# A change to a kernel

A Trainium2 kernel in raw Bass. Each change is traced through the code before it is run; then its result is given, and at the end why.

## The inputs

From the reference program:

~~~python
kernel_name = 'mk_early_fusion_d1_tok_img4096_r4_e81023'
~~~

The reference program's inputs, by name, type and shape:

~~~text
x: float32 [16, 128, 64, 2]
txt: float32 [16, 32, 1024]
L0_tok_log_dt: float32 [128]
L0_tok_B: float32 [128, 64, 2]
L0_tok_inv_A_real: float32 [128, 64]
L0_tok_A_imag: float32 [128, 64]
L0_attn_Wq: float32 [1024, 1024]
L0_attn_Wk: float32 [1024, 256]
L0_attn_Wv: float32 [1024, 256]
L0_attn_Wo: float32 [1024, 1024]
L0_ffn_weight: float32 [1024, 1024]
L0_ffn_bias: float32 [1024]
L0_ffn_gate_w: float32 [8, 1024]
L0_ffn_in_channel_scale: float32 [8, 1024]
L0_ffn_out_channel_scale: float32 [8, 1024]
~~~

## The kernel

This version passes the check below. Parts that the changes do not touch are left out, as marked.

~~~python
import concourse.bass as bass
from concourse import mybir
from contextlib import ExitStack
import numpy as np
F32 = mybir.dt.float32
F16 = mybir.dt.float16
BF16 = mybir.dt.bfloat16
I32 = mybir.dt.int32
ALU = mybir.AluOpType
ACT = mybir.ActivationFunctionType
AX = mybir.AxisListType
P = 128
HEADS = 128
CH = 16
MODES = 64
LEN = 1024
JL = 128
IH = LEN // JL
ROUND = 12582912.0
TURN = 6.283184
HC = 8
def s4d_block(nc, par_d, xr_d, xi_d, digit_d, phase_d, h_d):
    with ExitStack() as ctx:
        def sb(name, shape, dt=F32):
            return ctx.enter_context(nc.sbuf_tensor(name, shape, dt))
        def sem(name):
            return ctx.enter_context(nc.semaphore(name))
        par = sb("s4_par", [P, 5, HEADS])
        xr = sb("s4_xr", [P, HEADS, CH])
# ... lines 30 to 49 stand in the diff
        pang = g2[:, :, :, :, :].rearrange("p s h i c -> p (s h i c)").rearrange("p (a h i) -> p a h i", a=2, i=IH)
        hall = sb("s4_hall", [P, IH * CH, HEADS])
        ps = [[ctx.enter_context(nc.psum_tensor(f"s4_ps{s}{b}", [P, 4, P], F32)) for b in range(2)] for s in range(2)]
        loaded, loaded_x = sem("s4_loaded"), sem("s4_loaded_x")
        chain = sem("s4_chain")
# ... lines 55 to 72 stand in the diff
            sp.dma_start(digit[:, :], digit_d).then_inc(loaded, 16)
# ... lines 74 to 85 stand in the diff
            def link(ins):
                done[0] += 1
                ins.then_inc(chain, 1)
# ... lines 89 to 96 stand in the diff
                link(v.scalar_tensor_tensor(a, b, -0.693145751953125, a, ALU.mult, ALU.add))
                link(v.scalar_tensor_tensor(a, b, -1.42860682030941723e-6, a, ALU.mult, ALU.add))
                link(v.tensor_scalar(c, a, 1.0 / 5040, None, ALU.mult))
                for k in (720, 120, 24, 6, 2, 1):
# ... lines 101 to 115 stand in the diff
            link(v.tensor_scalar(turns[:, :], t[3], -1.0, None, ALU.mult))
            def fraction(out, y, shift):
                link(v.tensor_scalar(out, y, shift, ROUND, ALU.add, ALU.add))
                return v.scalar_tensor_tensor(out, out, ROUND, y, ALU.subtract, ALU.subtract)
            fraction(t[4], turns[:, :], 0.0).then_inc(trig_in, 1)
            fraction(t[5], turns[:, :], 0.25).then_inc(trig_in, 1)
            link(v.tensor_tensor(ptmp[:, 0, :, :], turns[:, :].unsqueeze(2).broadcast_to([P, HEADS, IH]),
# ... lines 123 to 130 stand in the diff
            dve.wait_ge(trig_out, 2)
            zr, zi, br, bi = t[8], t[9], par[:, 3, :], par[:, 4, :]
            link(v.tensor_tensor(zr, ez[:, :], t[5], ALU.mult))
            link(v.tensor_tensor(zi, ez[:, :], t[4], ALU.mult))
            link(v.tensor_scalar(zr, zr, 1.0, None, ALU.subtract))
            link(v.tensor_tensor(t[0], br, zr, ALU.mult))
            link(v.tensor_tensor(t[1], bi, zi, ALU.mult))
            link(v.tensor_tensor(t[10], t[0], t[1], ALU.subtract))
            link(v.tensor_tensor(t[0], br, zi, ALU.mult))
# ... lines 140 to 149 stand in the diff
            dve.wait_ge(trig_out, 4)
            dve.wait_ge(expo_out, 1)
            fr = t[8].unsqueeze(2).broadcast_to([P, HEADS, IH])
            fi = t[9].unsqueeze(2).broadcast_to([P, HEADS, IH])
            psin, pcos = pang[:, 0, :, :], pang[:, 1, :, :]
            link(v.tensor_tensor(psin, psin, pamp[:, :, :], ALU.mult))
            link(v.tensor_tensor(pcos, pcos, pamp[:, :, :], ALU.mult))
            a, b = ptmp[:, 0, :, :], ptmp[:, 1, :, :]
            link(v.tensor_tensor(a, pcos, fr, ALU.mult))
            link(v.tensor_tensor(b, psin, fi, ALU.mult))
            link(v.tensor_tensor(y1[0:MODES, :, :], a[0:MODES], b[0:MODES], ALU.subtract))
            link(v.tensor_tensor(y2[MODES:P, :, :], b[MODES:P], a[MODES:P], ALU.subtract))
            link(v.tensor_tensor(a, pcos, fi, ALU.mult))
            link(v.tensor_tensor(b, psin, fr, ALU.mult))
            link(v.tensor_tensor(a, a, b, ALU.add))
            link(v.tensor_scalar(y2[0:MODES, :, :], a[0:MODES], -1.0, None, ALU.mult))
# ... lines 166 to 205 stand in the diff
        def _(act):
# ... lines 207 to 241 stand in the diff
EPS = 1e-5
XS = 32.0
SHIFT = 4096.0
QKB = 5
A0, A1, BT = slice(0, 128), slice(128, 256), slice(256, 320)
FRONT = ["mean1", "var1", *(f"qk{j}{ab}" for j in (4, 0, 1, 2, 3) for ab in "ab"), "v01", "v2", "maxT"]
USES = ("atA00 atA01 atA10 atA11 atB o0 o1 mean1 o2 o3 o4 var1 o5 o6 o7 qk4a qk4b mean2 qk0a qk0b qk1a qk1b var2 "
# ... lines 249 to 252 left out
assert len(USES) % BANKS == 0
# ... lines 254 to 267 left out
def rest(nc, D, h_d, out_d):
    with ExitStack() as ctx:
        def sb(name, shape, dt=F32):
            return ctx.enter_context(nc.sbuf_tensor(name, shape, dt))
        def sem(name):
            return ctx.enter_context(nc.semaphore(name))
        wqk = sb("wqk", [P, 2, KB, QKB * 256], F16)
        wv = sb("wv", [P, 2, KB, 256], F16)
        wo = sb("wo", [P, 2, KB, DIM], F16)
        wf = sb("wf", [P, KB, DIM], F16)
        wg = sb("wg", [P, 2, KB, EXPERTS], F16)
        experts = sb("experts", [4 * EXPERTS, 2, DIM], F16)
        inv = sb("inv", [P, 8])
        fac = sb("fac", [P, 8])
        bias = sb("bias", [P, KB])
# ... lines 283 to 290 left out
        consts = sb("consts", [P, 8])
        weights_block(nc, D, locals())
        pairs_block(nc, D, h_d, out_d, locals())
def weights_block(nc, D, W):
    with ExitStack() as ctx:
        def sb(name, shape, dt=F32):
            return ctx.enter_context(nc.sbuf_tensor(name, shape, dt))
# ... lines 298 to 304 stand in the diff
        mx = sb("wl_largest", [P, 8])
        mxa = sb("wl_largest_all", [P, 8])
        scale = sb("scale", [P, 8])
        ehi = sb("ehi", [4 * EXPERTS, 2, DIM], F16)
# ... lines 309 to 324 stand in the diff
            sp.dma_start(emask[:, :], D["masks"]).then_inc(ld_c, 16)
# ... lines 326 to 337 stand in the diff
        def _(act):
            def hi(dst, src, k):
# ... lines 340 to 355 stand in the diff
            done = [0]
            def link(ins):
                done[0] += 1
                ins.then_inc(chain, 1)
                dve.wait_ge(chain, done[0])
            def largest(k, src, rows=slice(0, P)):
                return v.tensor_reduce(mx[rows, k:k + 1], src, AX.XY if len(src.shape) > 2 else AX.X, ALU.max, apply_absolute_value=True)
            def scales(cols):
                link(v.tensor_scalar(mxa[:, cols], mxa[:, cols], 1e-30, 1e30, ALU.max, ALU.min))
                link(v.tensor_scalar(inv[:, cols].bitcast(I32), mxa[:, cols].bitcast(I32), 0x7F800000, None, ALU.bitwise_and))
                v.tensor_scalar(scale[:, cols].bitcast(I32), inv[:, cols].bitcast(I32), -1.0, float(254 << 23), ALU.mult, ALU.add).then_inc(sc_ready, 1)
# ... lines 367 to 389 stand in the diff
            v.tensor_copy(W["identb"][:, :], emask[:, 0:P])
            v.tensor_copy(W["avg"][:, :], emask[:, P:2 * P])
# ... lines 392 to 403 stand in the diff
            for e in range(2):
# ... lines 405 to 418 stand in the diff
            pass
def pairs_block(nc, D, h_d, out_d, W):
    with ExitStack() as ctx:
        def sb(name, shape, dt=F32):
            return ctx.enter_context(nc.sbuf_tensor(name, shape, dt))
        def sem(name):
            return ctx.enter_context(nc.semaphore(name))
        wqk, wv, wo, wf, wg, experts, fac, bias = (W[n] for n in ("wqk", "wv", "wo", "wf", "wg", "experts", "fac", "bias"))
# ... lines 427 to 441 left out
        vv = sb("vv", [P, 2, 3, NKV, HD + 1], F16)
        att = sb("att", [P, 10, NKV, HD])
# ... lines 444 to 452 left out
        g1 = sb("g1_", [P, 3, 1])
# ... lines 454 to 457 left out
        sa = [ctx.enter_context(nc.psum_tensor(f"sa{b}", [P, 512], F32)) for b in range(3)]
        po = ctx.enter_context(nc.psum_tensor("po", [P, 512], F32))
        h_loaded, res_loaded, stored = sem("h_loaded"), sem("res_loaded"), sem("stored")
        stacked = [sem(f"stacked{j}") for j in range(QKB)]
        rows_loaded = sem("rows_loaded")
        pj_full = [sem(f"pj_full{b}") for b in range(BANKS)]
        pj_free = [sem(f"pj_free{b}") for b in range(BANKS)]
        sa_full = [sem(f"sa_full{b}") for b in range(3)]
        sa_free = [sem(f"sa_free{b}") for b in range(3)]
        po_full, po_free = sem("po_full"), sem("po_free")
        dchain, achain = {"front": sem("dchain_front"), "back": sem("dchain_back")}, {i: sem(f"achain{i}") for i in (1, 2)}
        init = sem("init")
        sum_ready, squared, rough, norm_ready, hi_made, x_ready = (
            {i: sem(f"{name}{i}") for i in (1, 2)} for name in ("sum_ready", "squared", "rough", "norm_ready", "hi_made", "x_ready"))
        rot_ready, rot_hi, rope_ready = sem("rot_ready"), sem("rot_hi"), sem("rope_ready")
        v_hi, qb_ready = sem("v_hi"), sem("qb_ready")
        split_hi, split_ready = ([sem(f"{name}{r}") for r in range(3)] for name in ("split_hi", "split_ready"))
        split_used = [sem("split_used0"), sem("split_used1"), po_full]
        at_hi = sem("at_hi")
        gexp_in, gexp_out, rout_ready = sem("gexp_in"), sem("gexp_out"), sem("rout_ready")
        y_hi, y_ready = sem("y_hi"), sem("y_ready")
        f_done = sem("f_done")
# ... lines 480 to 489 left out
        def steps(eng, program):
            program(Step(-1, back=False))
            with eng.Fori(0, NPAIR - 1) as p:
                program(Step(p))
            program(Step(NPAIR - 1, front=False))
        BB = [slice(256, 288), slice(288, 320)]
        AB = [A0, A1]
        @block.sync
        def _(sp):
            def step(s):
                p, q = s.p, s.q
                if s.front and s.back:
                    sp.wait_ge(y_ready, KB * p + CREDIT)
                if s.front:
                    sp.dma_start(xc[:, :, 0:256], h_d[q, :, :, :, :].rearrange("j i b h -> j i (b h)")).then_inc(h_loaded, 16)
                    sp.dma_start(xc[:, :, 256:320], D["txt"][q, :, :, :]).then_inc(h_loaded, 16)
                if s.back:
                    sp.wait_ge(stored, 16 * p + CREDIT)
                    sp.dma_start(h2[:, :, 0:256], h_d[p, :, :, :, :].rearrange("j i b h -> j i (b h)")).then_inc(res_loaded, 16)
                    sp.dma_start(h2[:, :, 256:320], D["txt"][p, :, :, :]).then_inc(res_loaded, 16)
                if s.front:
                    for n, j in enumerate((4, 0, 1, 2, 3)):
                        sp.wait_ge(rope_ready, QKB * q + n + 1)
                        parts = (0, 1, 0) if j == 4 else (0, 0, 1)
                        for g, hl in enumerate(parts):
                            for ab in range(2):
                                r = 32 * g + 16 * ab
                                dst = ks[r:r + 16, :, :] if j == 4 else qs[r:r + 16, 8 * j:8 * j + 8, :]
                                sp.dma_start(dst, rt[:, n % 2, ab, hl, :]).then_inc(stacked[n], 16)
                    read(sp, "maxT", s)
                    for hl in range(2):
                        sp.dma_start(qs[96 + hl:97 + hl, :, 0:256], mt[:, hl, 0:256]).then_inc(rows_loaded, 16)
                        for b in range(2):
                            sp.dma_start(qs[96 + hl:97 + hl, :, BB[b]].rearrange("p (k h) q -> p k h q", h=4),
                                         mt[0:NKV, hl, 256 + 128 * b:384 + 128 * b].rearrange("p (h q) -> p h q", h=4)).then_inc(rows_loaded, 16)
                if s.back:
                    sp.wait_ge(f_done, KB * (p + 1))
                    sp.dma_start(out_d[p, :, :, :], h2[:, :, :]).then_inc(stored, 16)
            steps(sp, step)
            sp.wait_ge(stored, 16 * NPAIR + CREDIT)
        @block.tensor
        def _(pe):
# ... lines 532 to 536 left out
            def split_product(out, w_hi, w_lo, x, cols=slice(0, T)):
                for k in range(KB):
                    mm(out, w_hi(k), x[:, 0, k, cols], start=(k == 0), stop=False)
                    mm(out, w_hi(k), x[:, 1, k, cols], start=False, stop=False)
                    last = mm(out, w_lo(k), x[:, 0, k, cols], start=False, stop=(k == KB - 1))
                return last
# ... lines 543 to 547 left out
            def step(s):
                p, q = s.p, s.q
                def scores(kv):
                    for b in range(2):
                        pe.wait_ge(sa_free[b], 16 * p + 8 + kv + CREDIT)
                        s_ = sa[b][:, :].rearrange("p (h q) -> p h q", h=4)
                        mm(s_, identb[:, :], maskK[:, 0:P].unsqueeze(1).broadcast_to([P, 4, P]), start=True, stop=False, skip_group_check=True)
                        mm(s_, ks[0:98, kv, AB[b]], qs[0:98, 4 * kv:4 * kv + 4, AB[b]],
# ... lines 556 to 560 left out
                    s_ = sa[2][:, 256:512].rearrange("p (b h q) -> p b h q", b=2, h=4)
                    mm(s_, identb[:, :], maskK[:, P:].rearrange("p (b q) -> p b q", b=2).unsqueeze(2).broadcast_to([P, 2, 4, 32]),
                       start=True, stop=False, skip_group_check=True)
                    mm(s_, ks[0:98, kv, 192:320], qs[0:98, 4 * kv:4 * kv + 4, BT].rearrange("p h (b q) -> p b h q", b=2),
                       start=False, stop=True, skip_group_check=True).then_inc(sa_full[2], 1)
                def values(kv):
                    pe.wait_ge(po_free, NKV * p + kv + CREDIT)
                    o = po[:, 0:330].rearrange("p (n d) -> p n d", n=10)
                    def weighted(n, terms):
                        for i, (sl, c, t) in enumerate(terms):
                            c = slice(c, c + 128)
                            mm(o[:, n, :], ph[:, 0, sl, c], vv[:, 0, t, kv, :], start=(i == 0), stop=False)
                            mm(o[:, n, :], ph[:, 0, sl, c], vv[:, 1, t, kv, :], start=False, stop=False)
                            last = mm(o[:, n, :], ph[:, 1, sl, c], vv[:, 0, t, kv, :], start=False, stop=(i == len(terms) - 1))
                        return last
                    for b in range(2):
                        pe.wait_ge(split_ready[b], NKV * p + kv + 1)
                        for h in range(4):
                            last = weighted(4 * b + h, [(b, 128 * h, b)])
                        last.then_inc(split_used[b], 1)
                    pe.wait_ge(split_ready[2], NKV * p + kv + 1)
                    for b in range(2):
                        last = weighted(8 + b, [(2, 128 * b, b), (2, 256 + 128 * b, 2)])
                    last.then_inc(po_full, 1)
                def attention():
# ... lines 586 to 592 left out
                    for kh in range(2):
                        for b in range(2):
                            ps, f = bank(f"atA{kh}{b}", s)
                            for h in range(4):
                                last = nc.tensor.transpose(ps[:, 128 * h:128 * h + 128], att[:, 4 * b + h, 4 * kh:4 * kh + 4, :].rearrange("p k d -> p (k d)"), ident[:, :])
                            last.then_inc(f, 1)
                    ps, f = bank("atB", s)
                    for kh in range(2):
                        for b in range(2):
                            last = nc.tensor.transpose(ps[:, 256 * kh + 128 * b:256 * kh + 128 * b + 128], att[:, 8 + b, 4 * kh:4 * kh + 4, :].rearrange("p k d -> p (k d)"), ident[:, :])
                    last.then_inc(f, 1)
                    read(pe, "atB", s)
                def o_product(m):
                    ps, f = bank(f"o{m}", s)
                    c = slice(128 * m, 128 * m + 128)
                    split_product(ps[:, 0:T], lambda k: wo[:, 0, k, c], lambda k: wo[:, 1, k, c], x2).then_inc(f, 1)
                def qk_product(j):
                    for a in range(2):
                        ps, f = bank(f"qk{j}{'ab'[a]}", s)
                        c = slice(256 * j + 128 * a, 256 * j + 128 * a + 128)
                        split_product(ps[:, 0:T], lambda k: wqk[:, 0, k, c], lambda k: wqk[:, 1, k, c], x1).then_inc(f, 1)
                def v_product(t):
# ... lines 615 to 618 left out
                    cols = (A0, A1, slice(192, 320))[t]
                    o = ps[:, 256 * (t % 2):256 * (t % 2) + 256]
                    for k in range(KB):
                        mm(o, x1[:, 0, k, cols], wv[:, 0, k, :], start=(k == 0), stop=False)
                        mm(o, x1[:, 0, k, cols], wv[:, 1, k, :], start=False, stop=False)
                        last = mm(o, x1[:, 1, k, cols], wv[:, 0, k, :], start=False, stop=(k == KB - 1))
                    if t >= 1:
                        last.then_inc(f, 1)
                def maxima_scores(kv):
# ... lines 628 to 632 left out
                    for b in range(2):
# ... lines 634 to 636 left out
                        for h in range(4):
                            last = mm(s[:, h, :], qs[0:96, 4 * kv + h, AB[b]], ks[0:96, kv, AB[b]], start=False, stop=(h == 3), skip_group_check=True)
                        last.then_inc(sa_full[b], 1)
# ... lines 640 to 642 left out
                    for b in range(2):
                        texts = qb[0:96, b, 4 * kv:4 * kv + 4, :].rearrange("p h q -> p (h q)")
                        mm(s[:, b, 0:128], texts, ks[0:96, kv, AB[b]], start=True, stop=False, skip_group_check=True)
                        last = mm(s[:, b, 128:160], texts, ks[0:96, kv, BB[b]], start=False, stop=(b == 1), skip_group_check=True)
                    last.then_inc(sa_full[2], 1)
                def maxima_by_head():
# ... lines 649 to 653 left out
                    for b in range(2):
                        last = nc.tensor.transpose(ps[0:NKV, 256 + 128 * b:384 + 128 * b], mxb[:, b, :], ident[:, :])
                    last.then_inc(f, 1)
                def gate_logits():
                    pe.wait_ge(x_ready[2], p + 1)
                    ps, f = bank("gate", s)
                    for t, cols in enumerate((A0, A1, BT)):
                        n = 64 if t == 2 else P
                        o = ps[0:n, 8 * t:8 * t + 8]
                        for k in range(KB):
                            mm(o, x2[:, 0, k, cols], wg[:, 0, k, :], start=(k == 0), stop=False)
                            mm(o, x2[:, 0, k, cols], wg[:, 1, k, :], start=False, stop=False)
                            last = mm(o, x2[:, 1, k, cols], wg[:, 0, k, :], start=False, stop=(k == KB - 1))
                    last.then_inc(f, 1)
                def routing_by_expert():
# ... lines 669 to 671 left out
                    for t, cols in enumerate((A0, A1, BT)):
                        n = 64 if t == 2 else P
                        last = nc.tensor.transpose(pt[:, cols], rr[0:n, t, :, :].rearrange("p a e -> p (a e)"), ident16[0:n, 0:n])
                    last.then_inc(f, 1)
                    read(pe, "routT", s)
                def in_scale(m):
                    ps, f = bank(f"in{m}", s)
                    mm(ps[:, 0:T], experts[:, 0, 128 * m:128 * m + 128], rT[:, :], start=True, stop=True).then_inc(f, 1)
                def ffn_product(m):
                    c = slice(128 * m, 128 * m + 128)
                    ps, f = bank(f"os{m}", s)
                    mm(ps[:, 0:T], experts[:, 1, c], rT[:, :], start=True, stop=True).then_inc(f, 1)
                    ps, f = bank(f"f{m}", s)
                    if m == 0:
                        pe.wait_ge(y_ready, KB * (p + 1) + CREDIT)
                    for k in range(KB):
                        mm(ps[:, 0:T], wf[:, k, c], x2[:, 0, k, :], start=(k == 0), stop=False)
                        last = mm(ps[:, 0:T], wf[:, k, c], x2[:, 1, k, :], start=False, stop=(k == KB - 1))
                    last.then_inc(f, 1)
# ... lines 691 to 740 left out
        def _(act):
            A = nc.scalar.activation
            nc.scalar.preload_act_table_set("natural_log_exp_and_others")
            def step(s):
# ... lines 745 to 748 left out
                def rough_rstd(i, pair):
                    ps = full(act, f"var{i}", s)
                    A(rstd[:, :], ps[:, 0:T], ACT.Ln, bias=consts[:, 0:1]).then_inc(achain[i], 1)
                    act.wait_ge(achain[i], pair + 1)
                    A(rstd[:, :], rstd[:, :], ACT.Exp, scale=-0.5).then_inc(rough[i], 1)
# ... lines 754 to 763 left out
                def v_high(t):
                    ps = full(act, "v01" if t < 2 else "v2", s)
                    A(vv[:, 0, t, :, 0:HD], ps[:, 256 * (t % 2):256 * (t % 2) + 256].rearrange("p (k d) -> p k d", k=NKV),
                      ACT.Copy, scale=1.0 / XS).then_inc(v_hi, 1)
# ... lines 768 to 770 left out
                def attention():
                    for kv in range(NKV):
                        for r in range(3):
# ... lines 774 to 776 left out
                            A(pf[:, r, :], sa[r][:, :], ACT.Exp, scale=fac[:, 0:1]).then_inc(sa_free[r], 1)
# ... lines 778 to 807 left out
                if s.back:
                    act.wait_ge(gexp_in, p + 1)
                    A(gl[:, :, :], gl[:, :, :], ACT.Exp, scale=fac[:, 2:3]).then_inc(gexp_out, 1)
# ... lines 811 to 820 left out
                if s.back:
                    for m in range(KB):
# ... lines 823 to 825 left out
                        A(os_[:, m % 2, :], ps[:, 0:T], ACT.Copy, scale=fac[:, 3:4]).then_inc(free(f"os{m}"), 1)
            steps(act, step)
        @block.gpsimd
        def _(pool):
            g = nc.gpsimd
            for s in (*pj_free, *sa_free, po_free, stored, y_ready, *stacked):
                pool.sem_inc(s, CREDIT)
# ... lines 833 to 835 left out
            g.memset(vv[:, 0, :, :, HD:HD + 1], 1.0).then_inc(init, 1)
            with pool.Fori(0, NPAIR) as p:
                for kv in range(NKV):
                    pool.wait_ge(split_hi[2], NKV * p + kv + 1)
                    g.tensor_tensor(ph[:, 1, 2, :], pf[:, 2, :], ph[:, 0, 2, :], ALU.subtract).then_inc(split_ready[2], 1)
        @block.vector
        def _(dve):
# ... lines 843 to 845 left out
            def step(s):
# ... lines 847 to 871 left out
                def low(i, pair, x, dst):
# ... lines 873 to 894 left out
                def v_low(t):
                    ps = full(dve, "v01" if t < 2 else "v2", s)
                    dve.wait_ge(v_hi, 3 * q + (2 if t < 2 else 3))
                    lo = v.scalar_tensor_tensor(vv[:, 1, t, :, 0:HD], ps[:, 256 * (t % 2):256 * (t % 2) + 256].rearrange("p (k d) -> p k d", k=NKV),
# ... lines 899 to 907 left out
                def maxima_split():
# ... lines 909 to 912 left out
                    for rows, cols in areas:
                        lo = v.scalar_tensor_tensor(mt[0:rows, 1, cols], ps[0:rows, cols], -1.0 / SHIFT, mt[0:rows, 0, cols], ALU.mult, ALU.subtract)
# ... lines 915 to 920 left out
                def attention():
# ... lines 922 to 939 left out
                    for kh in range(2):
                        lo = v.tensor_tensor(x2[:, 1, 4 * kh:4 * kh + 4, BT].rearrange("p h (b q) -> p b h q", b=2),
# ... lines 942 to 1046 left out
def fusion_kernel(nc, D, out_d):
    h_d = nc.dram_tensor("tok_result", (NPAIR, P, IH, 2, HEADS), F32, kind="Internal").ap()
    s4d_block(nc, D["par"], D["xr"], D["xi"], D["digit"], D["phase"], h_d)
    rest(nc, D, h_d, out_d)
def kernel(x, txt, L0_tok_log_dt, L0_tok_B, L0_tok_inv_A_real, L0_tok_A_imag, L0_attn_Wq, L0_attn_Wk, L0_attn_Wv,
# ... lines 1052 to 1056 left out
    def blocks(w, rows=None):
# ... lines 1058 to 1061 left out
    wq, wk, wv, wo, wf, wb, wg, ics, ocs = (np.asarray(a) for a in (
# ... lines 1063 to 1065 left out
    arrays["par"] = np.stack([np.tile(log_dt, (P, 1)), twice(inv_a.T), twice(a_im.T), twice(B[..., 0].T), twice(B[..., 1].T)], 1)
# ... lines 1067 to 1070 left out
    cols = ((8 * j + h) * HD + 2 * i + a).reshape(-1)
# ... lines 1072 to 1080 left out
    arrays["digit"] = np.tile(np.concatenate([np.arange(JL), JL * np.arange(IH)]).astype(np.float32), (P, 1))
    phase = np.zeros((P, 4), np.float32)
# ... lines 1083 to 1086 left out
    ang = np.repeat(inv_freq, 8)[:, None] * pos[None]
# ... lines 1088 to 1102 left out
    feed, D = {}, {}
# ... lines 1104 to 1106 left out
        D[name] = nc.dram_tensor(f"in_{name}", value.shape, F32, kind="ExternalInput").ap()
# ... lines 1108 to 1114 left out
~~~

## The check

Each version is built for the chip and then run in the instruction-level simulator with its race detector on. The run must end, and the outputs must be finite and agree with the reference within bounds. A version can fail by a data race, a semaphore race, a deadlock, NaN or inf, wrong values, a read of memory that it has not written, or a refusal by the build. The simulator fills memory that was never written with NaN and refuses most reads of bytes that still belong to an earlier tile.

## Change 1, to the kernel above

~~~diff
--- before.py
+++ after.py
@@ -30,20 +30,19 @@
         xi = sb("s4_xi", [P, HEADS, CH])
         digit = sb("s4_digit", [P, JL + IH])
         phase = sb("s4_phase", [P, 4])
-        dt_ = sb("s4_dt", [P, HEADS])
-        ea = sb("s4_ea", [P, HEADS])
+        dtea = sb("s4_dtea", [P, 2, HEADS])
+        dt_, ea = dtea[:, 0, :], dtea[:, 1, :]
         decay = sb("s4_decay", [P, HEADS])
         turns = sb("s4_turns", [P, HEADS])
         ez = sb("s4_ez", [P, HEADS])
         small = sb("s4_small", [P, 12, HEADS])
-        smalli = sb("s4_smalli", [P, HEADS], I32)
+        smalli = sb("s4_smalli", [P, 2, HEADS], I32)
         pamp = sb("s4_pamp", [P, HEADS, IH])
         y1 = sb("s4_y1", [P, HEADS, IH])
         y2 = sb("s4_y2", [P, HEADS, IH])
         low = sb("s4_low", [P, HEADS, JL])
-        whole = sb("s4_whole", [P, HC, JL])
+        whole = sb("s4_whole", [P, 2, HC, JL])
         ang = sb("s4_ang", [P, 2, HC, JL])
-        lowp = sb("s4_lowp", [P, 2, HC, JL])
         g1 = sb("s4_g1", [P, 2, HC, IH, CH])
         g2 = sb("s4_g2", [P, 2, HC, IH, CH])
         ptmp = g1[:, :, :, :, :].rearrange("p s h i c -> p (s h i c)").rearrange("p (a h i) -> p a h i", a=2, i=IH)
@@ -55,18 +54,14 @@
         expo_in, expo_out = sem("s4_expo_in"), sem("s4_expo_out")
         low_amp = sem("s4_low_amp")
         trig_in, trig_out = sem("s4_trig_in"), sem("s4_trig_out")
-        chunk_step = sem("s4_chunk_step")
-        y_ready = sem("s4_y_ready")
-        ang_in, ang_out = sem("s4_ang_in"), sem("s4_ang_out")
-        gi_ready = sem("s4_gi_ready")
-        ps_full = [[sem(f"s4_ps_full{s}{b}") for b in range(2)] for s in range(2)]
-        ops_free = [ps_full[s][1] for s in range(2)]
-        copied = [sem("s4_copied_vector"), sem("s4_copied_scalar")]
+        y_ready, low_product = sem("s4_y_ready"), sem("s4_low_product")
+        whole_ready, ang_rounded, ang_in, ang_out = sem("s4_whole_ready"), sem("s4_ang_rounded"), sem("s4_ang_in"), sem("s4_ang_out")
+        gr_ready, gi_ready, g_ready, low_ready = sem("s4_gr_ready"), sem("s4_gi_ready"), sem("s4_g_ready"), sem("s4_low_ready")
+        multiplied, copied = sem("s4_multiplied"), sem("s4_copied")
         stored = sem("s4_stored")
         block = ctx.enter_context(nc.Block())
         NCHUNK = HEADS // HC
-        def copy_out(copy, q, s, b):
-            copy(hall[:, :, bass.ds(q * HC + 4 * b, 4)], ps[s][b][:, :, :].rearrange("p h c -> p c h")).then_inc(copied[b], 1)
+        FREE = 2
         @block.sync
         def _(sp):
             sp.dma_start(par[:, :, :], par_d).then_inc(loaded, 16)
@@ -74,12 +69,13 @@
             sp.dma_start(phase[:, :], phase_d).then_inc(loaded, 16)
             sp.dma_start(xr[:, :, :], xr_d).then_inc(loaded_x, 16)
             sp.dma_start(xi[:, :, :], xi_d).then_inc(loaded_x, 16)
-            sp.wait_ge(copied[0], NCHUNK + 1)
-            sp.wait_ge(copied[1], NCHUNK + 1)
-            for pr in range(CH // 2):
-                for b in range(2):
-                    sp.dma_start(h_d[pr, :, :, b, :], hall[:, 2 * pr + b:IH * CH:CH, :]).then_inc(stored, 16)
-            sp.wait_ge(stored, 16 * CH)
+            for half in range(2):
+                sp.wait_ge(copied, NCHUNK // 2 * (half + 1) + FREE)
+                heads = slice(HEADS // 2 * half, HEADS // 2 * (half + 1))
+                for pr in range(CH // 2):
+                    for b in range(2):
+                        sp.dma_start(h_d[pr, :, :, b, heads], hall[:, 2 * pr + b:IH * CH:CH, heads]).then_inc(stored, 16)
+            sp.wait_ge(stored, 2 * 16 * CH)
         @block.vector
         def _(dve):
             done = [0]
@@ -89,8 +85,8 @@
                 dve.wait_ge(chain, done[0])
             v = nc.vector
             t = [small[:, k, :] for k in range(12)]
-            def exact_exp(out, x):
-                a, b, c = t[0], t[1], t[2]
+            def exact_exp(out, x, n):
+                a, b, c = (small[:, n * k:n * k + n, :] for k in range(3))
                 link(v.tensor_scalar(a, x, 88.0, -87.0, ALU.min, ALU.max))
                 link(v.tensor_scalar(b, a, 1.4426950408889634, ROUND, ALU.mult, ALU.add))
                 link(v.tensor_scalar(b, b, ROUND, None, ALU.subtract))
@@ -101,15 +97,14 @@
                     link(v.scalar_tensor_tensor(c, c, 1.0 / k, a, ALU.add, ALU.mult))
                 link(v.tensor_scalar(c, c, 1.0, None, ALU.add))
                 link(v.tensor_scalar(b, b, 127.0, 8388608.0, ALU.add, ALU.mult))
-                link(v.tensor_copy(smalli[:, :], b))
-                link(v.tensor_tensor(out, c, smalli[:, :].bitcast(F32), ALU.mult))
+                link(v.tensor_copy(smalli[:, 0:n, :], b))
+                link(v.tensor_tensor(out, c, smalli[:, 0:n, :].bitcast(F32), ALU.mult))
             dve.wait_ge(loaded, 48)
-            exact_exp(dt_[:, :], par[:, 0, :])
-            exact_exp(ea[:, :], par[:, 1, :])
-            link(v.scalar_tensor_tensor(decay[:, :], ea[:, :], -1.0, dt_[:, :], ALU.mult, ALU.mult))
+            exact_exp(dtea[:, :, :], par[:, 0:2, :], 2)
+            link(v.scalar_tensor_tensor(decay[:, :], ea, -1.0, dt_, ALU.mult, ALU.mult))
             v.tensor_tensor(pamp[:, :, :], decay[:, :].unsqueeze(2).broadcast_to([P, HEADS, IH]),
                             digit[:, JL:].unsqueeze(1).broadcast_to([P, HEADS, IH]), ALU.mult).then_inc(expo_in, 1)
-            link(v.tensor_tensor(turns[:, :], par[:, 2, :], dt_[:, :], ALU.mult))
+            link(v.tensor_tensor(turns[:, :], par[:, 2, :], dt_, ALU.mult))
             link(v.tensor_scalar(turns[:, :], turns[:, :], float(1 / (2 * np.pi)), None, ALU.mult))
             link(v.tensor_scalar(t[3], turns[:, :], ROUND, None, ALU.add))
             link(v.scalar_tensor_tensor(t[3], t[3], ROUND, turns[:, :], ALU.subtract, ALU.subtract))
@@ -123,8 +118,8 @@
                                  digit[:, JL:].unsqueeze(1).broadcast_to([P, HEADS, IH]), ALU.mult))
             fraction(pang[:, 0, :, :], ptmp[:, 0, :, :], 0.0).then_inc(trig_in, 1)
             fraction(pang[:, 1, :, :], ptmp[:, 0, :, :], 0.25).then_inc(trig_in, 1)
-            exact_exp(ez[:, :], decay[:, :])
-            link(v.tensor_tensor(t[6], ea[:, :], ea[:, :], ALU.mult))
+            exact_exp(ez[:, :].unsqueeze(1), decay[:, :].unsqueeze(1), 1)
+            link(v.tensor_tensor(t[6], ea, ea, ALU.mult))
             link(v.tensor_tensor(t[7], par[:, 2, :], par[:, 2, :], ALU.mult))
             link(v.tensor_tensor(t[6], t[6], t[7], ALU.add))
             link(v.reciprocal(t[6], t[6]))
@@ -140,10 +135,10 @@
             link(v.tensor_tensor(t[1], bi, zr, ALU.mult))
             link(v.tensor_tensor(t[11], t[0], t[1], ALU.add))
             link(v.tensor_tensor(t[0], t[11], par[:, 2, :], ALU.mult))
-            link(v.tensor_tensor(t[1], t[10], ea[:, :], ALU.mult))
+            link(v.tensor_tensor(t[1], t[10], ea, ALU.mult))
             link(v.tensor_tensor(t[0], t[0], t[1], ALU.subtract))
             link(v.scalar_tensor_tensor(t[8], t[0], 2.0, t[6], ALU.mult, ALU.mult))
-            link(v.tensor_tensor(t[0], t[11], ea[:, :], ALU.mult))
+            link(v.tensor_tensor(t[0], t[11], ea, ALU.mult))
             link(v.tensor_tensor(t[1], t[10], par[:, 2, :], ALU.mult))
             link(v.tensor_tensor(t[0], t[0], t[1], ALU.add))
             link(v.scalar_tensor_tensor(t[9], t[0], -2.0, t[6], ALU.mult, ALU.mult))
@@ -166,40 +161,48 @@
             v.tensor_scalar(y1[MODES:P, :, :], a[MODES:P], -1.0, None, ALU.mult).then_inc(y_ready, 1)
             dve.wait_ge(y_ready, 1)
             dve.wait_ge(loaded_x, 32)
-            with dve.Fori(0, NCHUNK // 2) as it:
-                steps = [0]
-                def step(ins):
-                    steps[0] += 1
-                    ins.then_inc(chunk_step, 1)
-                    dve.wait_ge(chunk_step, 10 * it + steps[0])
+            def angle(q, s):
+                dve.wait_ge(whole_ready, q + 1)
+                dve.wait_ge(low_ready, q + 1)
+                v.tensor_scalar(ang[:, s], whole[:, s], phase[:, 0:1], ROUND, ALU.add, ALU.add).then_inc(ang_rounded, 1)
+                dve.wait_ge(ang_rounded, q + 1)
+                v.scalar_tensor_tensor(ang[:, s], ang[:, s], ROUND, whole[:, s], ALU.subtract, ALU.subtract).then_inc(ang_in, 1)
+            def operands(q, s):
+                hs = bass.ds(q * HC, HC)
+                dve.wait_ge(multiplied, q + 1)
+                v.tensor_tensor(g1[:, s], xr[:, hs, :].unsqueeze(2).broadcast_to([P, HC, IH, CH]),
+                                y1[:, hs, :].unsqueeze(3).broadcast_to([P, HC, IH, CH]), ALU.mult).then_inc(gr_ready, 1)
+                dve.wait_ge(gr_ready, q + 1)
+                dve.wait_ge(gi_ready, q + 1)
+                v.tensor_tensor(g1[:, s], g1[:, s], g2[:, s], ALU.add).then_inc(g_ready, 1)
+                dve.wait_ge(ang_out, q + 1)
+                v.tensor_tensor(low[:, hs, :], low[:, hs, :], ang[:, s], ALU.mult).then_inc(low_ready, 1)
+            angle(0, 0)
+            with dve.Fori(0, NCHUNK // 2 - 1) as it:
                 for s in range(2):
-                    q = 2 * it + s
-                    hs = bass.ds(q * HC, HC)
-                    step(v.tensor_tensor(whole[:, :, :], turns[:, hs].unsqueeze(2).broadcast_to([P, HC, JL]),
-                                         digit[:, 0:JL].unsqueeze(1).broadcast_to([P, HC, JL]), ALU.mult))
-                    step(v.tensor_scalar(ang[:, s], whole[:, :, :], phase[:, 0:1], ROUND, ALU.add, ALU.add))
-                    v.scalar_tensor_tensor(ang[:, s], ang[:, s], ROUND, whole[:, :, :], ALU.subtract, ALU.subtract).then_inc(ang_in, 1)
-                    dve.wait_ge(ops_free[s], it + 1)
-                    step(v.tensor_tensor(g1[:, s], xr[:, hs, :].unsqueeze(2).broadcast_to([P, HC, IH, CH]),
-                                         y1[:, hs, :].unsqueeze(3).broadcast_to([P, HC, IH, CH]), ALU.mult))
-                    dve.wait_ge(gi_ready, q + 1)
-                    step(v.tensor_tensor(g1[:, s], g1[:, s], g2[:, s], ALU.add))
-                    dve.wait_ge(ang_out, q + 1)
-                    step(v.tensor_tensor(lowp[:, s], low[:, hs, :], ang[:, s], ALU.mult))
-                    dve.wait_ge(ps_full[s][0], it + 1)
-                    copy_out(v.tensor_copy, q, s, 0)
-                assert steps[0] == 10
+                    angle(2 * it + s + 1, 1 - s)
+                    operands(2 * it + s, s)
+            angle(NCHUNK - 1, 1)
+            for s in range(2):
+                operands(NCHUNK - 2 + s, s)
         @block.gpsimd
         def _(pool):
-            for s in (*ops_free, *copied):
-                pool.sem_inc(s, 1)
+            for s in (ang_in, g_ready, low_ready, multiplied, copied):
+                pool.sem_inc(s, FREE)
+            pool.wait_ge(expo_in, 1)
+            half = slice(HEADS // 2, HEADS)
+            nc.gpsimd.tensor_tensor(low[:, half, :], decay[:, half].unsqueeze(2).broadcast_to([P, HEADS // 2, JL]),
+                                    digit[:, 0:JL].unsqueeze(1).broadcast_to([P, HEADS // 2, JL]), ALU.mult).then_inc(low_product, 1)
             pool.wait_ge(y_ready, 1)
             pool.wait_ge(loaded_x, 32)
             with pool.Fori(0, NCHUNK // 2) as it:
                 for s in range(2):
                     q = 2 * it + s
                     hs = bass.ds(q * HC, HC)
-                    pool.wait_ge(ops_free[s], it + 1)
+                    pool.wait_ge(ang_in, q + 1)
+                    nc.gpsimd.tensor_tensor(whole[:, s], turns[:, hs].unsqueeze(2).broadcast_to([P, HC, JL]),
+                                            digit[:, 0:JL].unsqueeze(1).broadcast_to([P, HC, JL]), ALU.mult).then_inc(whole_ready, 1)
+                    pool.wait_ge(g_ready, q + 1)
                     nc.gpsimd.tensor_tensor(g2[:, s], xi[:, hs, :].unsqueeze(2).broadcast_to([P, HC, IH, CH]),
                                             y2[:, hs, :].unsqueeze(3).broadcast_to([P, HC, IH, CH]), ALU.mult).then_inc(gi_ready, 1)
         @block.scalar
@@ -207,35 +210,48 @@
             s_ = nc.scalar
             act.wait_ge(expo_in, 1)
             s_.activation(pamp[:, :, :], pamp[:, :, :], ACT.Exp).then_inc(expo_out, 1)
-            with act.Fori(0, HEADS // 4) as it:
-                for k in range(4):
-                    s_.activation(low[:, bass.ds(4 * it + k, 1), :], digit[:, 0:JL].unsqueeze(1), ACT.Exp,
-                                  scale=decay[:, bass.ds(4 * it + k, 1)]).then_inc(low_amp, 1)
+            def low_amplitudes(first, heads):
+                with act.Fori(first // 4, (first + heads) // 4) as it:
+                    for k in range(4):
+                        s_.activation(low[:, bass.ds(4 * it + k, 1), :], digit[:, 0:JL].unsqueeze(1), ACT.Exp,
+                                      scale=decay[:, bass.ds(4 * it + k, 1)]).then_inc(low_amp, 1)
+            low_amplitudes(0, HEADS // 4)
             act.wait_ge(trig_in, 4)
             for k, tile in enumerate((small[:, 4, :], small[:, 5, :], pang[:, 0, :, :], pang[:, 1, :, :])):
                 if k % 2:
                     s_.activation(tile, tile, ACT.Sin, scale=-TURN, bias=phase[:, 3:4]).then_inc(trig_out, 1)
                 else:
                     s_.activation(tile, tile, ACT.Sin, scale=-TURN).then_inc(trig_out, 1)
-            with act.Fori(0, NCHUNK // 2) as it:
+            low_amplitudes(HEADS // 4, HEADS // 4)
+            act.wait_ge(low_product, 1)
+            s_.activation(low[:, HEADS // 2:, :], low[:, HEADS // 2:, :], ACT.Exp).then_inc(low_amp, 1)
+            def sines(q, s):
+                act.wait_ge(ang_in, q + 1 + FREE)
+                s_.activation(ang[:, s], ang[:, s], ACT.Sin, scale=-TURN, bias=phase[:, 1:2]).then_inc(ang_out, 1)
+            def copy_out(q, s):
+                act.wait_ge(multiplied, q + 1 + FREE)
+                for b in range(2):
+                    last = s_.copy(hall[:, :, bass.ds(q * HC + 4 * b, 4)], ps[s][b][:, :, :].rearrange("p h c -> p c h"))
+                last.then_inc(copied, 1)
+            sines(0, 0)
+            with act.Fori(0, NCHUNK // 2 - 1) as it:
                 for s in range(2):
-                    q = 2 * it + s
-                    act.wait_ge(ang_in, q + 1)
-                    s_.activation(ang[:, s], ang[:, s], ACT.Sin, scale=-TURN, bias=phase[:, 1:2]).then_inc(ang_out, 1)
-                    act.wait_ge(ps_full[s][1], it + 2)
-                    copy_out(s_.copy, q, s, 1)
+                    sines(2 * it + s + 1, 1 - s)
+                    copy_out(2 * it + s, s)
+            sines(NCHUNK - 1, 1)
+            for s in range(2):
+                copy_out(NCHUNK - 2 + s, s)
         @block.tensor
         def _(pe):
             with pe.Fori(0, NCHUNK // 2) as it:
                 for s in range(2):
                     q = 2 * it + s
-                    pe.wait_ge(chunk_step, 10 * it + 5 * s + 5)
-                    for b in range(2):
-                        pe.wait_ge(copied[b], q + 1)
-                        for k in range(4):
-                            last = nc.tensor.matmul(ps[s][b][:, k, :], lowp[:, s, 4 * b + k, :],
-                                                    g1[:, s, 4 * b + k].rearrange("p i c -> p (i c)"), start=True, stop=True)
-                        last.then_inc(ps_full[s][b], 1)
+                    pe.wait_ge(low_ready, q + 1 + FREE)
+                    pe.wait_ge(copied, q + 1)
+                    for k in range(HC):
+                        last = nc.tensor.matmul(ps[s][k // 4][:, k % 4, :], low[:, bass.ds(q * HC + k, 1), :].rearrange("p h j -> p (h j)"),
+                                                g1[:, s, k].rearrange("p i c -> p (i c)"), start=True, stop=True)
+                    last.then_inc(multiplied, 1)
 DIM, T, NPAIR, KB = 1024, 320, 8, 8
 NQ, NKV, HD = 32, 8, 32
 EXPERTS = 8
@@ -298,7 +314,8 @@
         def sem(name):
             return ctx.enter_context(nc.semaphore(name))
         raw = sb("raw", [P, KB, 1024])
-        raw2 = sb("raw2", [P, KB, 1024])
+        rawkv = sb("rawkv", [P, KB, 512])
+        rawo = sb("rawo", [P, KB, 1024])
         rawg = sb("rawg", [P, KB, EXPERTS])
         rawe = sb("rawe", [4 * EXPERTS, 2, DIM])
         emask = sb("emask", [P, 4 * P + 32 + 64])
@@ -309,16 +326,18 @@
         elo = sb("elo", [4 * EXPERTS, 2, DIM], F16)
         wqk, wv, wo, wf, wg, experts, inv, fac = (W[n] for n in ("wqk", "wv", "wo", "wf", "wg", "experts", "inv", "fac"))
         consts = W["consts"]
-        ld_c, ld_a, ld_b, ld_e = sem("wl_const"), sem("wl_raw"), sem("wl_raw2"), sem("wl_experts")
+        ld_c, ld_q, ld_kv, ld_o, ld_f, ld_e = (sem(f"wl_{name}") for name in ("const", "wq", "wkv", "wo", "wf", "experts"))
+        mxq = sb("wl_largest_q", [P, 2])
         chain, mx_ready, all_ready = sem("wl_chain"), sem("wl_mx"), sem("wl_all")
         sc_ready, hi_ready, lo_ready, sign_ready = sem("wl_scale"), sem("wl_hi"), sem("wl_lo"), sem("wl_sign")
         block = ctx.enter_context(nc.Block())
-        raw_t = {"q": (raw, 1024), "k": (raw2, 256), "v": (raw2, 256), "o": (raw, 1024)}
         @block.sync
         def _(sp):
-            sp.dma_start(raw[:, :, :], D["wq"]).then_inc(ld_a, 16)
-            sp.dma_start(raw2[:, :, 0:256], D["wk"]).then_inc(ld_b, 16)
-            sp.dma_start(raw2[:, :, 256:512], D["wv"]).then_inc(ld_b, 16)
+            for half in range(2):
+                blocks = slice(KB // 2 * half, KB // 2 * (half + 1))
+                sp.dma_start(raw[:, blocks, :], D["wq"][:, blocks, :]).then_inc(ld_q, 16)
+            sp.dma_start(rawkv[:, :, 0:256], D["wk"]).then_inc(ld_kv, 16)
+            sp.dma_start(rawkv[:, :, 256:512], D["wv"]).then_inc(ld_kv, 16)
             sp.dma_start(rawg[:, :, :], D["wg"]).then_inc(ld_e, 16)
             sp.dma_start(rawe[:, :, :], D["we"]).then_inc(ld_e, 16)
             sp.dma_start(consts[:, :], D["consts"]).then_inc(ld_e, 16)
@@ -326,12 +345,12 @@
             sp.dma_start(W["cosT"][:, :], D["cos"]).then_inc(ld_c, 16)
             sp.dma_start(W["sinT"][:, :], D["sin"]).then_inc(ld_c, 16)
             sp.dma_start(W["bias"][:, :], D["bias"]).then_inc(ld_c, 16)
-            sp.wait_ge(lo_ready, 3)
-            sp.dma_start(raw[:, :, :], D["wo"]).then_inc(ld_a, 16)
-            sp.dma_start(raw2[:, :, :], D["wf"]).then_inc(ld_b, 16)
+            sp.dma_start(rawo[:, :, :], D["wo"]).then_inc(ld_o, 16)
+            sp.wait_ge(lo_ready, 1)
+            sp.dma_start(raw[:, :, :], D["wf"]).then_inc(ld_f, 16)
         @block.gpsimd
         def _(pool):
-            for n, cols in ((1, slice(0, 3)), (2, slice(4, 7)), (3, slice(3, 4))):
+            for n, cols in ((1, slice(0, 1)), (2, slice(1, 3)), (3, slice(4, 7)), (4, slice(3, 4))):
                 pool.wait_ge(mx_ready, n)
                 nc.gpsimd.partition_all_reduce(mxa[:, cols], mx[:, cols], P, bass.bass_isa.ReduceOp.max).then_inc(all_ready, 1)
         @block.scalar
@@ -340,16 +359,17 @@
                 nc.scalar.activation(dst, src, ACT.Copy, scale=scale[:, k:k + 1]).then_inc(hi_ready, 1)
             act.wait_ge(sc_ready, 1)
             hi(wqk[:, 0, :, 0:1024], raw[:, :, :], 0)
-            hi(wqk[:, 0, :, 1024:1280], raw2[:, :, 0:256], 1)
-            hi(wv[:, 0], raw2[:, :, 256:512], 2)
             act.wait_ge(sc_ready, 2)
+            hi(wqk[:, 0, :, 1024:1280], rawkv[:, :, 0:256], 1)
+            hi(wv[:, 0], rawkv[:, :, 256:512], 2)
+            act.wait_ge(sc_ready, 3)
             hi(wg[:, 0], rawg[:, :, :], 4)
             for e in range(2):
                 nc.scalar.activation(ehi[:, e], rawe[:, e], ACT.Copy, scale=scale[0:32, 5 + e:6 + e]).then_inc(hi_ready, 1)
-            act.wait_ge(ld_b, 48)
-            nc.scalar.activation(wf[:, :, :], raw2[:, :, :], ACT.Sign).then_inc(sign_ready, 1)
-            act.wait_ge(sc_ready, 3)
-            hi(wo[:, 0], raw[:, :, :], 3)
+            act.wait_ge(sc_ready, 4)
+            hi(wo[:, 0], rawo[:, :, :], 3)
+            act.wait_ge(ld_f, 16)
+            nc.scalar.activation(wf[:, :, :], raw[:, :, :], ACT.Sign).then_inc(sign_ready, 1)
         @block.vector
         def _(dve):
             v = nc.vector
@@ -367,23 +387,21 @@
             def lo(dst, src, hi_, k, rows=slice(0, P)):
                 return v.scalar_tensor_tensor(dst, src, scale[rows, k:k + 1], hi_, ALU.mult, ALU.subtract)
             link(v.memset(mx[:, :], 0.0))
-            dve.wait_ge(ld_a, 16)
-            link(largest(0, raw[:, :, :]))
-            dve.wait_ge(ld_b, 32)
-            link(largest(1, raw2[:, :, 0:256]))
-            largest(2, raw2[:, :, 256:512]).then_inc(mx_ready, 1)
+            for half in range(2):
+                dve.wait_ge(ld_q, 16 * (half + 1))
+                link(v.tensor_reduce(mxq[:, half:half + 1], raw[:, KB // 2 * half:KB // 2 * (half + 1), :], AX.XY, ALU.max, apply_absolute_value=True))
+            v.tensor_reduce(mx[:, 0:1], mxq[:, :], AX.X, ALU.max).then_inc(mx_ready, 1)
+            dve.wait_ge(ld_kv, 32)
+            link(largest(1, rawkv[:, :, 0:256]))
+            largest(2, rawkv[:, :, 256:512]).then_inc(mx_ready, 1)
+            dve.wait_ge(all_ready, 1)
+            scales(slice(0, 1))
+            dve.wait_ge(all_ready, 2)
+            scales(slice(1, 3))
             dve.wait_ge(ld_e, 48)
             link(largest(4, rawg[:, :, :]))
             link(largest(5, rawe[:, 0], slice(0, 32)))
             largest(6, rawe[:, 1], slice(0, 32)).then_inc(mx_ready, 1)
-            dve.wait_ge(all_ready, 1)
-            scales(slice(0, 3))
-            dve.wait_ge(all_ready, 2)
-            scales(slice(4, 7))
-            dve.wait_ge(sc_ready, 2)
-            link(v.tensor_scalar(fac[:, 0:1], inv[:, 0:1], inv[:, 1:2], float(HD ** -0.5), ALU.mult, ALU.mult))
-            link(v.tensor_scalar(fac[:, 2:3], inv[:, 4:5], 1.0 / XS, None, ALU.mult))
-            link(v.tensor_scalar(fac[:, 3:4], inv[:, 5:6], inv[:, 6:7], 1.0 / XS, ALU.mult, ALU.mult))
             dve.wait_ge(ld_c, 64)
             v.tensor_copy(W["ident"][:, :], emask[:, 0:P])
             v.tensor_copy(W["ident16"][:, :], emask[:, 0:P])
@@ -392,12 +410,24 @@
             v.tensor_copy(W["maskA"][:, :], emask[:, 2 * P:3 * P])
             v.tensor_copy(W["maskB"][:, :], emask[:, 3 * P:3 * P + 32])
             v.tensor_copy(W["maskK"][:, :], emask[:, 3 * P + 32:])
+            dve.wait_ge(all_ready, 3)
+            scales(slice(4, 7))
+            dve.wait_ge(sc_ready, 3)
+            link(v.tensor_scalar(fac[:, 0:1], inv[:, 0:1], inv[:, 1:2], float(HD ** -0.5), ALU.mult, ALU.mult))
+            link(v.tensor_scalar(fac[:, 2:3], inv[:, 4:5], 1.0 / XS, None, ALU.mult))
+            link(v.tensor_scalar(fac[:, 3:4], inv[:, 5:6], inv[:, 6:7], 1.0 / XS, ALU.mult, ALU.mult))
             dve.wait_ge(hi_ready, 1)
             lo(wqk[:, 1, :, 0:1024], raw[:, :, :], wqk[:, 0, :, 0:1024], 0).then_inc(lo_ready, 1)
+            dve.wait_ge(ld_o, 16)
+            largest(3, rawo[:, :, :]).then_inc(mx_ready, 1)
             dve.wait_ge(hi_ready, 2)
-            lo(wqk[:, 1, :, 1024:1280], raw2[:, :, 0:256], wqk[:, 0, :, 1024:1280], 1).then_inc(lo_ready, 1)
+            lo(wqk[:, 1, :, 1024:1280], rawkv[:, :, 0:256], wqk[:, 0, :, 1024:1280], 1).then_inc(lo_ready, 1)
+            dve.wait_ge(all_ready, 4)
+            scales(slice(3, 4))
             dve.wait_ge(hi_ready, 3)
-            lo(wv[:, 1], raw2[:, :, 256:512], wv[:, 0], 2).then_inc(lo_ready, 1)
+            lo(wv[:, 1], rawkv[:, :, 256:512], wv[:, 0], 2).then_inc(lo_ready, 1)
+            dve.wait_ge(sc_ready, 4)
+            link(v.tensor_scalar(fac[:, 1:2], inv[:, 2:3], inv[:, 3:4], None, ALU.mult))
             dve.wait_ge(hi_ready, 4)
             link(lo(wg[:, 1], rawg[:, :, :], wg[:, 0], 4))
             dve.wait_ge(hi_ready, 6)
@@ -405,14 +435,8 @@
                 link(lo(elo[:, e], rawe[:, e], ehi[:, e], 5 + e, slice(0, 32)))
             link(v.tensor_scalar(elo[:, :, :], elo[:, :, :], consts[0:32, 2:3], None, ALU.mult))
             link(v.scalar_tensor_tensor(experts[:, :, :], ehi[:, :, :], consts[0:32, 1:2], elo[:, :, :], ALU.mult, ALU.add))
-            dve.wait_ge(ld_a, 32)
-            largest(3, raw[:, :, :]).then_inc(mx_ready, 1)
-            dve.wait_ge(all_ready, 3)
-            scales(slice(3, 4))
-            dve.wait_ge(sc_ready, 3)
-            link(v.tensor_scalar(fac[:, 1:2], inv[:, 2:3], inv[:, 3:4], None, ALU.mult))
             dve.wait_ge(hi_ready, 7)
-            link(lo(wo[:, 1], raw[:, :, :], wo[:, 0], 3))
+            link(lo(wo[:, 1], rawo[:, :, :], wo[:, 0], 3))
             dve.wait_ge(sign_ready, 1)
         @block.tensor
         def _(pe):
~~~

### Trace

1. The hunks, in order.
 - s4 buffers: `dtea` replaces `dt_`/`ea`; `smalli` and `whole` gain a dimension of 2; `lowp` goes.
 - s4 semaphores: replaced; `FREE = 2`.
 - s4 sync: `h_d` stored in two halves of heads, gated on `copied`.
 - `exact_exp`: takes `n`, slices `small` by n.
 - Users of `ea`/`dt_`: renamed.
 - DVE chunk loop: `angle`/`operands`, `low` scaled in place.
 - Pool: credits, the product in `low[:, 64:128]`, `whole`, `g2`.
 - ACT: `low_amplitudes` in parts, `sines`, `copy_out`.
 - PE: one loop of 8 matmuls over two banks.
 - Weights buffers: `raw2` becomes `rawkv` and `rawo`; `mxq` is new; load semaphores split.
 - Weights sync: `wq` in two DMAs, `wo` to `rawo`, `wf` to `raw`.
 - Weights pool, ACT, DVE: four scale groups instead of three, order moved.

2. `exact_exp(dtea, par[:, 0:2, :], 2)`: a = `small[0:2]`, b = `small[2:4]`, c = `small[4:6]`, shapes [P,2,128]. It ends, every step linked, before `t[3]`, `t[4]`, `t[5]` are written. The later n=1 call uses slots 0, 1, 2, while ACT may be taking sines of slots 4 and 5: disjoint. `smalli[:, 0:n, :]` is written before its bitcast is read. Closed.

3. Does the upper half of `low` have one ordered history? Pool writes heads 64..127 after `expo_in` 1; `decay` was linked before that increment. ACT waits `low_product` 1, then takes Exp in place. The loops cover `Fori(0, 8)` = heads 0..31 and `Fori(8, 16)` = heads 32..63. DVE first touches `low` in `operands(0)` after `ang_out` 1, and `sines(0, 0)` follows all of those ACT writes in ACT's strict FIFO. `low_amp` had no waiter before either. The amplitudes are closed by that chain.

4. Chunk credits on DVE and Pool. `low_ready` starts at 2. `angle(0)` wants 1, `angle(1)` wants 2, `angle(2)` wants 3, hence `operands(0)` finished. In the middle, `angle(8)` wants 9 = 2 + 7, hence operands 0..6. Last, `angle(15)` wants 16 = 2 + 14, hence operands 0..13. So each `ang` slot has been read before reuse.
 Pool writes `whole` for q=2 at `ang_in` 3, after `angle(0)`, and `g2` for q=2 at `g_ready` 3, after sum 0. Can a credit be confused with a real increment? The credits are issued by Pool before `whole_ready` 1, and DVE cannot make its first increment of `ang_in`, `g_ready` or `low_ready` without `whole_ready` 1. Ordered.

5. PE and ACT. PE waits `low_ready` q+3: 3 at q=0, 18 at q=15, meaning its own product is done. The preceding `g1` sum sits earlier on the same strict FIFO DVE queue. `copied` q+1 at q=2 is 3 = 2+1, so chunk 0 has left `ps[0]`. DVE overwrites `g1[:, 0]` for q=2 at `multiplied` 3, after PE chunk 0. ACT copies q at `multiplied` q+3, after all eight matmuls, so no bank of `ps[s]` is read while PE writes it. Each matmul writes 128 fp32 columns, four to a bank, each alone in its group.
 Cycle? DVE `operands(0)` needs Pool's `g2(0)` and ACT's `sines(0)`; PE needs DVE; ACT issues `sines(1)` before `copy_out(0)`, and DVE's `angle(1)` precedes `operands(0)`. Everything advances. Last trips: DVE `angle(15)`, operands 14 and 15; ACT `sines(15)`, copies 14 and 15. Counts match.

6. Store of `hall`: half 0 waits `copied` 8+2 = 10, chunks 0..7 = heads 0..63; half 1 waits 18, all 16. The final wait is 2·16·16 = 512 for 32 DMAs. Closed.

7. Space in the weights block, bytes per partition. Printed outer buffers: 40960 + 8192 + 32768 + 16384 + 256 + 4096 + 128 = 102784. Local ones: 32768 + 16384 + 32768 + 256 + 8192 + 2432 + 96 + 8192 + 8 = 101096. Sum 203880, against about 208 KiB, leaving about 8,900 for the constants in the lines left out. The copies printed into those (identities, masks, `cosT`, `sinT`) suggest some 5 to 6 KB, though their declarations are not shown. No refusal follows from the print.

8. Scale order. `mx_ready` 1: q; 2: k,v; 3: gate and experts; 4: o. Pool reduces columns 0, 1:3, 4:7, 3 in that order. `sc_ready` 1..4 matches ACT's waits, and `hi_ready` is q1, k2, v3, g4, e5, e6, o7, matching the DVE waits. `raw` is refilled with `wf` after `lo_ready` 1, which follows both maxima, ACT's `hi` and the DVE `lo`. `ld_f` has one DMA, `ld_o` one, `ld_kv` is waited for at its full 32, `ld_e` at 48, `ld_c` at 64.

9. Remaining: `ld_q`. Sync issues
 `sp.dma_start(raw[:, blocks, :], D["wq"][:, blocks, :]).then_inc(ld_q, 16)`
 twice, for blocks 0:4 and 4:8, with nothing between. DVE does
 `dve.wait_ge(ld_q, 16 * (half + 1))`, so 16 and then 32. Is 16 proof that blocks 0:4 are in? Both DMAs may be in flight. Each of 16 SDMA engines adds its own +1 as its share lands, and the Trainium skill's page "DMA: Bandwidth & Descriptors" states that completion is not FIFO per issuing engine, and that with two DMAs in flight on one semaphore an early wait can pass on the second's increments. For instance, 15 increments from the first half and 1 from the second give 16, while one engine's partitions of blocks 0:4 have not landed.

10. Does anything else order it? The reduce that follows,
 `v.tensor_reduce(mxq[:, half:half + 1], raw[:, KB // 2 * half:...`,
 reads blocks 0:4 immediately on that wait. The only earlier DVE wait is the memset's chain link, which says nothing of DMA. The second DMA is not held back by any wait on sync. Compare the removed code: `ld_a` reached 16 with a single DMA out, since the next one on it stood behind `lo_ready` 3; `ld_b` was waited for at 32 with two out. The intermediate threshold over two outstanding transfers is new, and it stays open.

11. Weighing. The pipelined s4 loop, the in-place `low` and the reordered scales all close. The `ld_q` wait of 16 can be met by increments of either DMA, on every build of this code, whatever the timing of one run. The missing order also leaves the read of `raw` unprotected, a data race as consequence, but the root is a wait that different increments can meet. The forecast is a semaphore race on `ld_q`; the main uncertainty is whether the detector regards two DMAs from one queue as finishing in order.

Verdict before the run: it fails with a semaphore race (chance of passing: 14 in 100).

### Result

The version was refused by the build.

~~~text
AssertionError: a register-held lhsT / LDWEIGHTS address is not supported with float32 operands
  line 1133, in kernel: fusion_kernel(nc, D, out_d)
  line 1073, in fusion_kernel: s4d_block(nc, D["par"], D["xr"], D["xi"], D["digit"], D["phase"], h_d)
  line 244, in s4d_block: @block.tensor
  line 252, in _: last = nc.tensor.matmul(ps[s][k // 4][:, k % 4, :], low[:, bass.ds(q * HC + k, 1), :].rearrange("p h j -> p (h j)"),
~~~

## Trying a fix

The build refuses a float32 `lhsT` at a register-held address; the message's line 252 is the matmul reading `low[:, bass.ds(q * HC + k, 1), :]`, where `q` comes from `Fori`. The change set this off by removing `lowp`, whose index `s` is a Python number. The product needs a fixed address. A new 8192-byte tile would bring the s4 buffers from 205360 to 213552 bytes a partition, above the about 212,800 available. `small` is dead once `y_ready` is set, so 16 slots of it hold both halves of `lowp` for 2048 more bytes. `operands(q, s)` already waits for PE chunk q-2 before the product. No other printed `lhsT` in the s4 block uses a register. Separately, step 9 found that `ld_q` at 16 can be met by either DMA; each half gets its own semaphore.

~~~diff
--- before.py
+++ after.py
@@ -36,5 +36,6 @@
         turns = sb("s4_turns", [P, HEADS])
         ez = sb("s4_ez", [P, HEADS])
-        small = sb("s4_small", [P, 12, HEADS])
+        small = sb("s4_small", [P, 16, HEADS])
+        lowp = small[:, :, :].rearrange("p (s h) j -> p s h j", s=2)
         smalli = sb("s4_smalli", [P, 2, HEADS], I32)
         pamp = sb("s4_pamp", [P, HEADS, IH])
@@ -177,5 +178,5 @@
                 v.tensor_tensor(g1[:, s], g1[:, s], g2[:, s], ALU.add).then_inc(g_ready, 1)
                 dve.wait_ge(ang_out, q + 1)
-                v.tensor_tensor(low[:, hs, :], low[:, hs, :], ang[:, s], ALU.mult).then_inc(low_ready, 1)
+                v.tensor_tensor(lowp[:, s], low[:, hs, :], ang[:, s], ALU.mult).then_inc(low_ready, 1)
             angle(0, 0)
             with dve.Fori(0, NCHUNK // 2 - 1) as it:
@@ -250,5 +251,5 @@
                     pe.wait_ge(copied, q + 1)
                     for k in range(HC):
-                        last = nc.tensor.matmul(ps[s][k // 4][:, k % 4, :], low[:, bass.ds(q * HC + k, 1), :].rearrange("p h j -> p (h j)"),
+                        last = nc.tensor.matmul(ps[s][k // 4][:, k % 4, :], lowp[:, s, k, :],
                                                 g1[:, s, k].rearrange("p i c -> p (i c)"), start=True, stop=True)
                     last.then_inc(multiplied, 1)
@@ -328,4 +329,5 @@
         consts = W["consts"]
         ld_c, ld_q, ld_kv, ld_o, ld_f, ld_e = (sem(f"wl_{name}") for name in ("const", "wq", "wkv", "wo", "wf", "experts"))
+        ld_q = (ld_q, sem("wl_wq_second"))
         mxq = sb("wl_largest_q", [P, 2])
         chain, mx_ready, all_ready = sem("wl_chain"), sem("wl_mx"), sem("wl_all")
@@ -336,5 +338,5 @@
             for half in range(2):
                 blocks = slice(KB // 2 * half, KB // 2 * (half + 1))
-                sp.dma_start(raw[:, blocks, :], D["wq"][:, blocks, :]).then_inc(ld_q, 16)
+                sp.dma_start(raw[:, blocks, :], D["wq"][:, blocks, :]).then_inc(ld_q[half], 16)
             sp.dma_start(rawkv[:, :, 0:256], D["wk"]).then_inc(ld_kv, 16)
             sp.dma_start(rawkv[:, :, 256:512], D["wv"]).then_inc(ld_kv, 16)
@@ -389,5 +391,5 @@
             link(v.memset(mx[:, :], 0.0))
             for half in range(2):
-                dve.wait_ge(ld_q, 16 * (half + 1))
+                dve.wait_ge(ld_q[half], 16)
                 link(v.tensor_reduce(mxq[:, half:half + 1], raw[:, KB // 2 * half:KB // 2 * (half + 1), :], AX.XY, ALU.max, apply_absolute_value=True))
             v.tensor_reduce(mx[:, 0:1], mxq[:, :], AX.X, ALU.max).then_inc(mx_ready, 1)
~~~

The stationary operand has a fixed address in each half, and the s4 total becomes 207408 bytes. The last uses of `small` are linked on DVE or covered by `trig_out` 4, so the product may overwrite it; `multiplied` guards its reuse and `low_ready` its reading. Each `wq` wait now counts one DMA. The remaining risk is a fault hidden by the early refusal, chiefly the weights block's space, which rests on left-out declarations, or an order in the new chunk loop. Chance of passing: 77 in 100.

The patched version passed the check.

The run confirms that a fixed `lhsT` address removes the refusal, and that `small` can hold `lowp` for this check; the patched version was not run on a chip. The patch cures the fault for the check. It gives up scaling `low` in place. The product could instead go into `ang[:, s]`, if `angle` also waited for PE; that was not run. The split of `ld_q` and the limit of about 208 KiB were not tested alone.

## Why change 1 failed

The deciding rule comes from the builder's message: an offset that depends on a `Fori` variable is refused for the stationary operand when its dtype is float32. Before the change, `lowp[:, s, 4 * b + k, :]` had only Python integers as indices, so its address was fixed at build time. The register offset stood on `low[:, hs, :]`, a DVE operand, and the build accepts it there.

On a chip. The build refuses this version, so no program exists and nothing reaches a chip.

The trace in hindsight. Step 5 has the gap. It checked the matmul for order, columns and banks, and never quoted or tested its new stationary operand. The removed `lowp[:, s, 4 * b + k, :]`, the `Fori` variable in `q` and the F32 default of `sb` are all printed, and together they show the new form; the rule itself must be known from the builder.

Step 11 was false where it said that the in-place `low` closes, since that form is what the build refused. The verdict of a semaphore race missed the refusal.

The wait of 16 in step 9 is a real hazard by the Trainium skill's page "DMA: Bandwidth & Descriptors", because nothing orders the second DMA's increments after that wait or after those it counted. No run reached it: the first version was refused, and the patched version already has `ld_q[half]`, each waited for at 16. Whether the detector reports it is therefore not known. The sum of 203880 bytes in step 7 recounts correctly.

To carry over. When a matmul inside a `Fori` is pointed at a different buffer, check whether its lhsT offset now depends on the loop register and what dtype that buffer has; this builder refuses a register-held lhsT address with float32 operands.
